# A change to a kernel

A Trainium2 kernel in raw Bass. Each change is traced through the code before it is run; then its result is given, and at the end why.

## The inputs

From the reference program:

~~~python
kernel_name = 'mk_xattn_seq_d1_seqx_r8_237627'
_drawn_inputs = setup_inputs
def setup_inputs(seed: int=0):
    np.random.seed(seed)
    _w = jnp.asarray
    def _rec_inputs():
        import jax
        import jax.numpy as jnp
        _rk = jax.random.key(seed)
        x = -0.0002928 + 1 * jax.random.normal(jax.random.fold_in(_rk, 1), (64, 64, 256), jnp.float32)
        _lenS = 64 - jax.random.randint(jax.random.fold_in(_rk, 7), (64,), 0, max(1, 64 // 4) + 1, jnp.int32)
        _lenS2 = 64 - jax.random.randint(jax.random.fold_in(_rk, 8), (64,), 0, max(1, 64 // 4) + 1, jnp.int32)
        _ctx_2048P = jax.random.normal(jax.random.fold_in(_rk, 11), (64, 16, 256), jnp.float32)
        _ctx_2048c = jax.random.dirichlet(jax.random.fold_in(_rk, 511), 0.3 * jnp.ones((16,), jnp.float32), (64, 64))
        _ctx_2048t = jnp.einsum('bsk,bkd->bsd', _ctx_2048c, _ctx_2048P)
        _ctx_2048t = _ctx_2048t * jax.lax.rsqrt(jnp.mean(jnp.square(_ctx_2048t)) + 1e-12) * 0.953939
        ctx_2048 = -1.39393e-06 + 0.999914 * (_ctx_2048t + 0.3 * jax.random.normal(jax.random.fold_in(_rk, 611), (64, 64, 256), jnp.float32))
        return (x, ctx_2048)
    x, ctx_2048 = _rec_inputs()
    def _L0_xattn_setup():
        import jax, jax.numpy as jnp
        import numpy as np
        N, C, S, S2, H, CTX = (4, 64, 256, 256, 8, 64)
        EPS = 1e-05
        key = jax.random.key(seed)
        ks = jax.random.split(key, 6)
        sd = lambda fan: 1.0 / np.sqrt(fan)
        return {'input': jax.random.normal(ks[0], (N, C, S), jnp.float32), 'context': jax.random.normal(ks[1], (N, CTX, S2), jnp.float32), 'gamma': jnp.ones((C,), jnp.float32), 'beta': jnp.zeros((C,), jnp.float32), 'Wq': jax.random.normal(ks[2], (C * H, C), jnp.float32) * sd(C), 'bq': jnp.zeros((C * H,), jnp.float32), 'Wkv': jax.random.normal(ks[3], (C * H * 2, CTX), jnp.float32) * sd(CTX), 'bkv': jnp.zeros((C * H * 2,), jnp.float32), 'Wo': jax.random.normal(ks[4], (C, C * H), jnp.float32) * sd(C * H), 'bo': jnp.zeros((C,), jnp.float32)}
    _L0_xattn_all = _L0_xattn_setup()
    _L0_xattn_in = {k: v for k, v in _L0_xattn_all.items() if k in ('gamma', 'beta', 'Wq', 'bq', 'Wkv', 'bkv', 'Wo', 'bo')}
    del _L0_xattn_all
    return {'x': x, 'ctx_2048': ctx_2048, 'L0_xattn_gamma': _L0_xattn_in['gamma'], 'L0_xattn_beta': _L0_xattn_in['beta'], 'L0_xattn_Wq': _L0_xattn_in['Wq'], 'L0_xattn_bq': _L0_xattn_in['bq'], 'L0_xattn_Wkv': _L0_xattn_in['Wkv'], 'L0_xattn_bkv': _L0_xattn_in['bkv'], 'L0_xattn_Wo': _L0_xattn_in['Wo'], 'L0_xattn_bo': _L0_xattn_in['bo']}
def setup_inputs(seed=0):
    import zlib
    import numpy as np
    out = dict(_drawn_inputs(seed))
    spreads = {'L0_xattn_gamma': (1.0, 0.2),
     'L0_xattn_beta': (0.0, 0.1),
     'L0_xattn_bq': (0.0, 0.1),
     'L0_xattn_bkv': (0.0, 0.1),
     'L0_xattn_bo': (0.0, 0.1)}
    factors = {}
    for name, (base, spread) in spreads.items():
        noise = np.random.default_rng([zlib.crc32(name.encode()), seed]).standard_normal(out[name].shape)
        drawn = base * np.exp(spread * noise) if base else spread * noise
        out[name] = jnp.asarray(drawn.astype(out[name].dtype))
    for name, factor in factors.items():
        out[name] = (out[name] * factor).astype(out[name].dtype)
    return out
~~~

## The kernel

This version passes the check below. Parts that the changes do not touch are left out, as marked.

~~~python
from contextlib import ExitStack
import concourse.bass as bass
from concourse import mybir
F32 = mybir.dt.float32
F32R = mybir.dt.float32r
ALU = mybir.AluOpType
ACT = mybir.ActivationFunctionType
AX = mybir.AxisListType
B, C, S = 64, 64, 256
K, CK = 256, 64
H = 8
EPS = 1e-5
SCALE = float(C) ** -0.5
PS = 2
NPAIR = B // PS
UNITS = PS * H
# ... lines 17 to 55 stand in the diff
    def shift(self, n):
        return Pair(self.j, self.c + n)
    def exists(self):
        return not isinstance(self.j, int) or 0 <= self.c < NPAIR
    def first(self):
        return isinstance(self.j, int) and self.c == 0
    def parity(self):
        return self.c % 2
    def count(self, per_pair, k):
        return self.j * (2 * per_pair) + (per_pair * self.c + k)
    def dma_count(self, k):
        return self.j * 16 + 16 * (self.c // 2 + k)
    def rows(self):
        return self.j * (2 * PS) + PS * self.c
def of_step(pair, item):
    return (pair.shift(item // UNITS), item % UNITS)
def work(pair, order):
    for at, kind, item in in_order(order):
        owner = pair.shift(-int(at // UNITS))
        if owner.exists():
            yield kind, item, owner
def wait(eng, sem, value):
    if not isinstance(value, int) or value > 0:
        eng.wait_ge(sem, value)
def on_both_halves(vector):
    return vector.unsqueeze(0).broadcast_to([2, C])
# ... lines 82 to 84 left out
    with eng.Fori(0, (NPAIR - 2) // 2) as j:
        steps(Pair(j, 1))
        steps(Pair(j, 2))
    steps(Pair(0, NPAIR - 1))
    steps(Pair(0, NPAIR))
def build(nc, x, ctx, gamma, beta, Wq, bq, Wkv, bkv, Wo, bo, out):
    stack = ExitStack()
    with stack:
        def sb(name, shape, dt=F32):
            return stack.enter_context(nc.sbuf_tensor(name, shape, dt))
        def pb(name, shape):
            return stack.enter_context(nc.psum_tensor(name, shape, F32))
        def sem(name):
            return stack.enter_context(nc.semaphore(name))
        wq2 = sb("wq2", [128, HP, 2, C])
        wk = sb("wk", [128, HP, CK])
        wv2 = sb("wv2", [128, HP, 2, CK])
        wo = sb("wo", [C, H * C])
        bq_col = sb("bq_col", [128, HP])
        bv_col = sb("bv_col", [128, HP])
        bo2 = sb("bo2", [128, 1])
        gamma2 = sb("gamma2", [128, 1])
        beta_col = sb("beta_col", [C, 1])
# ... lines 108 to 121 stand in the diff
        minus_half = sb("minus_half", [128, PS])
        x2 = [sb(f"x2_{i}", [128, PS, S]) for i in range(2)]
        c2 = [sb(f"c2_{i}", [128, PS, K]) for i in range(2)]
        x_res = [sb(f"x_res_{i}", [128, S]) for i in range(2)]
        moments = sb("moments", [128, PS, 6])
        mean_var = sb("mean_var", [128, PS, 2])
        mean = sb("mean", [128, PS])
        centred = sb("centred", [128, PS])
        squared = sb("squared", [128, PS])
        spread = sb("spread", [128, PS])
# ... lines 132 to 151 stand in the diff
        qk_loaded = sem("qk_loaded")
        weights_loaded = sem("weights_loaded")
        x_loaded = [sem(f"x_loaded_{i}") for i in range(2)]
        c_loaded = [sem(f"c_loaded_{i}") for i in range(2)]
        x_res_loaded = [sem(f"x_res_loaded_{i}") for i in range(2)]
        y_free = [sem(f"y_free_{i}") for i in range(2)]
        consts_ready = sem("consts_ready")
        w_mm = sem("w_mm")
        w_act = sem("w_act")
        w_dve = sem("w_dve")
        moments_ready = sem("moments_ready")
        mean_var_ready = sem("mean_var_ready")
        mean_summed = sem("mean_summed")
        centred_ready = sem("centred_ready")
        squared_ready = sem("squared_ready")
        spread_ready = sem("spread_ready")
        var_summed = sem("var_summed")
# ... lines 169 to 182 stand in the diff
        recip_ready = sem("recip_ready")
        probs_ready = sem("probs_ready")
        probs_turned = sem("probs_turned")
        probs_t_act = sem("probs_t_act")
        probs_t_dve = sem("probs_t_dve")
        values_summed = sem("values_summed")
        values_ready = sem("values_ready")
        attended = sem("attended")
        y_ready = sem("y_ready")
        ACT_EVACS = [u for u in range(UNITS) if u not in DVE_EVACS]
        def probs_t_wait(eng, pair, unit):
            if unit in DVE_EVACS:
                order = sorted(DVE_EVACS)
                wait(eng, probs_t_dve, pair.count(len(order), order.index(unit) + 1))
            else:
                wait(eng, probs_t_act, pair.count(len(ACT_EVACS), ACT_EVACS.index(unit) + 1))
        qk_weights = [(gamma2[:, :], on_both_halves(gamma))] + [
            (wq2[:, :, i, :], Wq.rearrange("(p r) c -> r p c", r=128)) for i in range(2)]
        out_weights = [(wo[:, :], Wo), (bv_col[:, :], bkv[H * C:2 * H * C].rearrange("(p r) -> r p", r=128)),
                       (bo2[:, :], on_both_halves(bo))]
        k_weights = [(wk[:, :, :], Wkv[0:H * C, :].rearrange("(p r) c -> r p c", r=128))]
        v_weights = [(beta_col[:, :], beta.unsqueeze(1)), (bq_col[:, :], bq.rearrange("(p r) -> r p", r=128))] + [
            (wv2[:, :, i, :], Wkv[H * C:2 * H * C, :].rearrange("(p r) c -> r p c", r=128)) for i in range(2)]
        QK_DMAS = len(qk_weights) + len(k_weights)
        OTHER_DMAS = len(out_weights) + len(v_weights)
        def load_weights(eng, weights, loaded):
            for dst, src in weights:
                eng.dma_start(dst, src, allow_slow_non_contiguous=True).then_inc(loaded, 16)
        block = stack.enter_context(nc.Block())
        @block.sync
        def _(sync):
            def load_x(pair, row):
                p = pair.parity()
                src = x[bass.ds(row, PS), :, :].rearrange("s c q -> c s q")
                for half in range(2):
                    sync.dma_start(x2[p][64 * half:64 * half + 64, :, :], src).then_inc(x_loaded[p], 16)
            def load_c(pair, row):
                p = pair.parity()
                src = ctx[bass.ds(row, PS), :, :].rearrange("s c q -> c s q")
                for half in range(2):
                    sync.dma_start(c2[p][64 * half:64 * half + 64, :, :], src).then_inc(c_loaded[p], 16)
            load_x(Pair(0, 0), 0)
            for p in range(2):
                sync.sem_inc(y_free[p], 16)
            load_weights(sync, k_weights, qk_loaded)
            load_c(Pair(0, 0), 0)
            load_weights(sync, v_weights, weights_loaded)
            load_x(Pair(0, 1), 2)
            load_c(Pair(0, 1), 2)
# ... lines 232 to 266 stand in the diff
                steps(Pair(j, 1))
                steps(Pair(j, 2))
            for c in range(NPAIR - 3, NPAIR + 1):
                steps(Pair(0, c))
            for p in range(2):
                sync.wait_ge(y_free[p], 16 * (NPAIR // 2 + 1))
        @block.tensor
        def _(pe):
            def query_key_products():
# ... lines 276 to 282 stand in the diff
                for p in range(HP):
                    mm = pe.transpose(turned[0][:, C * p:C * p + C], wo[:, 128 * p:128 * p + 128], ident[0:64, 0:64])
                mm.then_inc(w_mm, 1)
                pe.wait_ge(w_act, 3)
                for p in range(HP):
                    pe.matmul(turned[1][:, p:p + 1], qk[0:64, 2 * p:2 * p + 2, :], beta_col[:, :], start=True, stop=True)
                for p in range(HP):
                    for r in (0, 64):
# ... lines 291 to 300 stand in the diff
                                   wv2[r:r + 64, h // 2, :, :], wo_t2[r:r + 64, h // 2, 0, :], start=True, stop=True)
                mm.then_inc(w_mm, 1)
                for p in range(HP):
# ... lines 304 to 345 stand in the diff
                if owner.exists():
                    probs_t_wait(pe, owner, v)
                for kt in range(KT):
                    for qt in range(QT):
# ... lines 350 to 383 stand in the diff
                wait(pe, spread_ready, pair.count(1, 1))
                pe.matmul(misc[:, PS:2 * PS], ones[:, :], spread[:, :], start=True, stop=True
                          ).then_inc(var_summed, 1)
            def steps(pair):
                for kind, item, owner in work(pair, PE_ORDER):
                    if kind == "proj" and owner.first():
                        if item == 0:
# ... lines 391 to 404 stand in the diff
                        sum_spreads(owner)
            pe.wait_ge(consts_ready, 4)
            walk(pe, steps)
        @block.scalar
        def _(act):
            def query_key_steps():
                act.wait_ge(qk_loaded, 16 * QK_DMAS)
# ... lines 412 to 426 stand in the diff
                    act.copy(u_t[:, i::2, :], turned[i][:, 0:HP * C].rearrange("r (p c) -> r p c", p=HP)
                             ).then_inc(w_act, 1)
            def copy_turned(pair, unit):
# ... lines 430 to 466 stand in the diff
                        copy_turned(owner, item)
                    else:
                        copy_values(owner, item)
            load_weights(act, qk_weights, qk_loaded)
            load_weights(act, out_weights, weights_loaded)
            walk(act, steps)
        @block.vector
        def _(dve):
            def query_key_steps():
# ... lines 476 to 523 stand in the diff
                for s in range(PS):
                    dve.bn_stats(moments[:, s, :], x2[p][:, s, :]).then_inc(moments_ready, 1)
            def channel_mean_var(pair):
                for s in range(PS):
                    dve.bn_aggr(mean_var[:, s, :], moments[:, s, :]).then_inc(mean_var_ready, 1)
            def channel_spread(pair):
                wait(dve, mean_summed, pair.count(1, 1))
                dve.tensor_copy(mean[:, :], misc[:, 0:PS]).then_inc(centred_ready, 1)
                dve.tensor_tensor(centred[:, :], mean_var[:, :, 0], misc[:, 0:PS], ALU.subtract
                                  ).then_inc(centred_ready, 1)
                wait(dve, centred_ready, pair.count(2, 2))
                dve.tensor_tensor(squared[:, :], centred[:, :], centred[:, :], ALU.mult).then_inc(squared_ready, 1)
                wait(dve, squared_ready, pair.count(1, 1))
                dve.tensor_tensor(spread[:, :], squared[:, :], mean_var[:, :, 1], ALU.add).then_inc(spread_ready, 1)
            def sample_variance(pair):
                wait(dve, var_summed, pair.count(1, 1))
                dve.tensor_scalar(variance[:, :], misc[:, PS:2 * PS], EPS, None, ALU.add).then_inc(variance_ready, 1)
# ... lines 541 to 573 stand in the diff
                        row_max(owner, item)
                    elif kind == "recip":
                        reciprocal(owner, item)
                    elif kind == "moments":
                        channel_moments(owner)
                        wait(dve, moments_ready, owner.count(2, 2))
                    elif kind == "mean_var":
                        channel_mean_var(owner)
                    elif kind == "spread":
                        channel_spread(owner)
                    elif kind == "sample_var":
# ... lines 585 to 592 stand in the diff
        @block.gpsimd
        def _(pool):
            pool.memset(ident[:, :], 0.0).then_inc(consts_ready, 1)
            pool.memset(ones[:, :], 1.0 / 128).then_inc(consts_ready, 1)
            pool.memset(minus_half[:, :], -0.5).then_inc(consts_ready, 1)
            pool.wait_ge(consts_ready, 3)
            pool.affine_select(out=ident[:, :], in_=ident[:, :], compare_op=ALU.not_equal, fill=1.0, base=0,
                               pattern=[[-1, 128]], channel_multiplier=1).then_inc(consts_ready, 1)
            def divide(pair, unit):
                wait(pool, recip_ready, pair.count(UNITS, unit + 1))
                p = probs[:, unit % PROBS, :, :]
                pool.tensor_tensor(p, p, recip[:, unit, :].unsqueeze(2).broadcast_to([128, QT, K]), ALU.mult
                                   ).then_inc(probs_ready, 1)
# ... lines 606 to 641 stand in the diff
    import numpy as np
    import concourse.bacc as bacc
    from concourse.bass_utils import run_bass_kernel_spmd
    nc = bacc.Bacc("TRN2", target_bir_lowering=False, num_devices=1)
    arrays, args = {}, []
    for name in _INS:
        a = np.ascontiguousarray(inputs[name])
        arrays[f"in_{name}"] = a
        args.append(nc.dram_tensor(f"in_{name}", a.shape, mybir.dt.from_np(a.dtype), kind="ExternalInput").ap())
    args.append(nc.dram_tensor("out", (B, C, S), F32, kind="ExternalOutput").ap())
    build(nc, *args)
    r = run_bass_kernel_spmd(nc, [arrays], core_ids=[0])
    return r.results[0]["out"]
~~~

## The check

Each version is built for the chip and then run in the instruction-level simulator with its race detector on. The run must end, and the outputs must be finite and agree with the reference within bounds. A version can fail by a data race, a semaphore race, a deadlock, NaN or inf, wrong values, a read of memory that it has not written, or a refusal by the build. The simulator fills memory that was never written with NaN and refuses most reads of bytes that still belong to an earlier tile.

## Change 1, to the kernel above

~~~diff
--- before.py
+++ after.py
@@ -17,39 +17,41 @@
 QT = S // 128
 KT = K // 128
 HP = H // 2
-FILL_BANKS = 4
+FILL_PAIRS = 2
 PT_BANKS = 2
 PROBS = 8
 PROBS_T = 8
 DVE_EVACS = frozenset(range(0, UNITS, 2))
 def every(kind, at, count, distance=1.0):
     return [(at + distance * i, kind, i) for i in range(count)]
-PROJ, VALUES, DISTANCE = -8.57, -4.16, 1.87
-PE_ORDER = (every("scores", -3.69, UNITS) + every("proj", PROJ, HP, 4) + every("turn", 1.26, UNITS)
-            + every("attend", 4.1, H, PS) + every("values", VALUES, PS * KT, DISTANCE)
+STEPS = UNITS // 2
+SCORES, PROJ, VALUES = -4.4, -9.2, -6.3
+PE_ORDER = (every("scores", SCORES, STEPS, 2) + every("proj", PROJ, HP // 2, 4) + every("turn", 1.26, UNITS)
+            + every("attend", 6.1, HP, 4) + every("values", VALUES, KT, 4)
             + [(-13.42, "mean", 0), (-11.99, "var", 0)])
-ACT_ORDER = (every("t_hi", PROJ + 0.21, HP, 4) + every("exp", -2.39, UNITS)
+ACT_ORDER = (every("t_even", PROJ + 0.4, HP // 2, 4) + every("exp", -2.39, UNITS)
              + [work for work in every("copy", 1.27, UNITS) if work[2] not in DVE_EVACS]
-             + every("values", VALUES + 0.38, PS * KT, DISTANCE))
-DVE_ORDER = (every("t_lo", PROJ + 1.08, HP, 4) + every("max", -3.24, UNITS) + every("recip", -1.98, UNITS)
+             + every("values", VALUES + 0.5, KT, 4))
+DVE_ORDER = (every("t_odd", PROJ + 0.6, HP // 2, 4) + every("max", -3.24, UNITS) + every("recip", -1.98, UNITS)
              + [work for work in every("copy", 0.93, UNITS) if work[2] in DVE_EVACS]
              + [(-15.75, "moments", 0), (-14.01, "mean_var", 0), (-13.2, "spread", 0),
-                (-12.47, "sample_var", 0), (-11.46, "norm", 0), (-7.73, "c_hi", 0), (18.63, "result", 0)])
-POOL_ORDER = every("divide", -1.67, UNITS) + [(-12.79, "root", 0), (-11.54, "x_lo", 0), (-7.21, "c_lo", 0)]
-SYNC_ORDER = (every("t_hi", PROJ + 0.21 + 0.5, HP, 4) + every("t_lo", PROJ + 1.08 + 1.0, HP, 4)
-              + [(-11.46 + 1.0, "load_x", 0), (-7.21 + 2.0, "load_c", 0), (8.5, "residual", 0),
-                 (18.63 + 1.0, "store", 0)])
+                (-12.47, "sample_var", 0), (-11.46, "norm", 0), (20.63, "result", 0)])
+POOL_ORDER = every("divide", -1.67, UNITS) + [(-12.79, "root", 0)]
+SYNC_ORDER = [(-11.46 + 1.0, "load_x", 0), (SCORES + 2 * STEPS - 0.5, "load_c", 0), (10.5, "residual", 0),
+              (20.63 + 1.0, "store", 0)]
 def in_order(order):
     return sorted(order, key=lambda work: work[0] % UNITS)
 _kinds = [_kind for _, _kind, _ in in_order(DVE_ORDER)]
 assert _kinds[(_kinds.index("moments") + 1) % len(_kinds)] != "mean_var"
-FILLS = [(_kind, _item, _at) for _at, _kind, _item in in_order(PE_ORDER) if _kind in ("scores", "proj")]
+FILLS = [(_kind, _item, _at) for _at, _kind, _item in in_order(PE_ORDER) if _kind in ("scores", "proj", "values")]
 NFILL = len(FILLS)
-assert NFILL % FILL_BANKS == 0
+assert NFILL % FILL_PAIRS == 0
 def fill_of(kind, item):
     return [f[:2] for f in FILLS].index((kind, item))
-def bank_of(kind, item):
-    return fill_of(kind, item) % FILL_BANKS
+def banks_of(kind, item):
+    return fill_of(kind, item) % FILL_PAIRS
+def unit_of(head, sample):
+    return 4 * (head // 2) + 2 * sample + head % 2
 class Pair:
     def __init__(self, j, c):
         self.j, self.c = j, c
@@ -108,14 +110,10 @@
         gamma_scaled = sb("gamma_scaled", [128, 1])
         qk = sb("qk", [128, H, CK])
         qk_gamma = sb("qk_gamma", [128, H, CK])
-        w_straight = sb("w_straight", [128, H, CK], F32R)
-        w_crossed = sb("w_crossed", [128, H, CK], F32R)
         d_part = sb("d_part", [128, HP])
         d_col = sb("d_col", [128, HP])
         wo_t2 = sb("wo_t2", [128, HP, 2, C])
         u_t = sb("u_t", [128, H, C])
-        u_straight = sb("u_straight", [128, H, C], F32R)
-        u_crossed = sb("u_crossed", [128, H, C], F32R)
         out_bias = sb("out_bias", [128, 1])
         ident = sb("ident", [128, 128])
         ones = sb("ones", [128, 128])
@@ -132,20 +130,15 @@
         variance = sb("variance", [128, PS])
         rstd = sb("rstd", [128, PS])
         xhat = [sb(f"xhat_{i}", [128, PS, S]) for i in range(2)]
-        x_stack = [sb(f"x_stack_{i}", [128, PS, S], F32R) for i in range(2)]
-        c_straight = [sb(f"c_straight_{i}", [128, PS, K], F32R) for i in range(2)]
-        c_crossed = [sb(f"c_crossed_{i}", [128, PS, K], F32R) for i in range(2)]
         values = [sb(f"values_{i}", [128, PS, KT, H, C]) for i in range(2)]
-        t_up = sb("t_up", [128, HP, PS, S], F32R)
-        t_low = sb("t_low", [128, HP, PS, S], F32R)
-        t_stack = sb("t_stack", [128, H, PS, S], F32R)
+        t = sb("t", [128, HP, PS, S])
         neg_max = sb("neg_max", [128, UNITS, QT])
         denom = sb("denom", [128, UNITS, QT])
         recip = sb("recip", [128, UNITS, QT])
         probs = sb("probs", [128, PROBS, QT, K])
         probs_t = sb("probs_t", [128, PROBS_T, KT, S])
         y = [sb(f"y_{i}", [128, S]) for i in range(2)]
-        fill = [pb(f"fill_{i}", [128, 512]) for i in range(FILL_BANKS)]
+        fill = [pb(f"fill_{i}", [128, 2, 512]) for i in range(FILL_PAIRS)]
         turned = [pb(f"turned_{i}", [128, 512]) for i in range(PT_BANKS)]
         out_bank = pb("out_bank", [128, 512])
         misc = pb("misc", [128, 512])
@@ -169,14 +162,9 @@
         variance_ready = sem("variance_ready")
         rstd_ready = sem("rstd_ready")
         xhat_ready = sem("xhat_ready")
-        x_hi_ready = sem("x_hi_ready")
-        x_stack_ready = sem("x_stack_ready")
-        c_hi_ready = sem("c_hi_ready")
-        c_lo_ready = sem("c_lo_ready")
         projected = sem("projected")
-        t_hi_ready = sem("t_hi_ready")
-        t_lo_ready = sem("t_lo_ready")
-        t_stacked = [sem(f"t_stacked_{i}") for i in range(HP)]
+        t_even_ready = sem("t_even_ready")
+        t_odd_ready = sem("t_odd_ready")
         scored = sem("scored")
         max_ready = sem("max_ready")
         exp_ready = sem("exp_ready")
@@ -232,35 +220,24 @@
             def steps(pair):
                 rows = {}
                 for kind, item, owner in work(pair, SYNC_ORDER):
-                    if kind not in ("t_hi", "t_lo"):
-                        row = (owner.shift(2) if kind.startswith("load") else owner).rows()
-                        rows[kind] = row if isinstance(row, int) else sync.snap(row)
+                    row = (owner.shift(2) if kind.startswith("load") else owner).rows()
+                    rows[kind] = row if isinstance(row, int) else sync.snap(row)
                 for kind, item, owner in work(pair, SYNC_ORDER):
                     p = owner.parity()
                     if kind == "load_x" and owner.shift(2).exists():
                         wait(sync, xhat_ready, owner.count(2, 2))
                         load_x(owner.shift(2), rows[kind])
                     elif kind == "load_c" and owner.shift(2).exists():
-                        wait(sync, c_lo_ready, owner.count(2, 2))
+                        wait(sync, scored, owner.count(STEPS, STEPS))
                         load_c(owner.shift(2), rows[kind])
                     elif kind == "residual":
-                        wait(sync, attended, owner.count(H, 1 - H))
+                        wait(sync, attended, owner.count(HP, 1 - HP))
                         sync.dma_start(x_res[p][:, :], x[bass.ds(rows[kind], PS), :, :].rearrange("s c q -> (s c) q")
                                        ).then_inc(x_res_loaded[p], 16)
                     elif kind == "store":
                         wait(sync, y_ready, owner.count(1, 1))
                         sync.dma_start(out[bass.ds(rows[kind], PS), :, :].rearrange("s c q -> (s c) q"),
                                        y[p][:, :]).then_inc(y_free[p], 16)
-                    elif kind == "t_hi":
-                        wait(sync, t_hi_ready, owner.count(HP, item + 1))
-                        for o in range(2):
-                            sync.dma_start(t_stack[0:64, 2 * item + o, :, :].bitcast(F32),
-                                           t_up[64 * o:64 * o + 64, item, :, :].bitcast(F32)).then_inc(t_stacked[item], 16)
-                    elif kind == "t_lo":
-                        wait(sync, t_lo_ready, owner.count(HP, item + 1))
-                        for o in range(2):
-                            sync.dma_start(t_stack[64:128, 2 * item + o, :, :].bitcast(F32),
-                                           t_low[64 * o:64 * o + 64, item, :, :].bitcast(F32)).then_inc(t_stacked[item], 16)
             for c in (-1, 0):
                 steps(Pair(0, c))
             with sync.Fori(0, (NPAIR - 4) // 2) as j:
@@ -276,7 +253,7 @@
                 pe.wait_ge(qk_loaded, 16 * QK_DMAS)
                 for h in range(H):
                     r = 64 * (h % 2)
-                    mm = pe.matmul(fill[h % 2][:, CK * (h // 2):CK * (h // 2) + CK],
+                    mm = pe.matmul(fill[0][:, h % 2, CK * (h // 2):CK * (h // 2) + CK],
                                    wq2[r:r + 64, h // 2, :, :], wk[r:r + 64, h // 2, :], start=True, stop=True)
                 mm.then_inc(w_mm, 1)
                 pe.wait_ge(weights_loaded, 16 * OTHER_DMAS)
@@ -291,10 +268,10 @@
                         mm = pe.matmul(turned[1][r:r + 64, HP + p:HP + p + 1], wk[r:r + 64, p, :],
                                        bq_col[r:r + 64, p:p + 1], start=True, stop=True)
                 mm.then_inc(w_mm, 1)
-                pe.wait_ge(w_dve, 4)
+                pe.wait_ge(w_dve, 1)
             def output_value_products():
-                pe.wait_ge(w_act, 6)
-                pe.wait_ge(w_dve, 6)
+                pe.wait_ge(w_act, 5)
+                pe.wait_ge(w_dve, 3)
                 for h in range(H):
                     r = 64 * (h % 2)
                     mm = pe.matmul(turned[h % 2][:, C * (h // 2):C * (h // 2) + C],
@@ -304,42 +281,60 @@
                     mm = pe.matmul(out_bank[:, 0:1], wo_t2[:, p, :, :], bv_col[:, p:p + 1],
                                    start=(p == 0), stop=(p == HP - 1))
                 mm.then_inc(w_mm, 1)
-            def free_bank(pair, k):
-                k -= FILL_BANKS
+            def free_banks(pair, k):
+                k -= FILL_PAIRS
                 if k < 0:
                     pair, k = pair.shift(-1), k + NFILL
                 kind, item, step = FILLS[k]
                 owner = pair.shift(-int(step // UNITS))
                 if owner.exists():
                     if kind == "scores":
-                        wait(pe, exp_ready, owner.count(UNITS, item + 1))
+                        wait(pe, exp_ready, owner.count(UNITS, 2 * item + 2))
+                    elif kind == "proj":
+                        wait(pe, t_even_ready, owner.count(HP // 2, item + 1))
+                        wait(pe, t_odd_ready, owner.count(HP // 2, item + 1))
                     else:
-                        wait(pe, t_lo_ready, owner.count(HP, item + 1))
-            def scores(pair, v, bank):
-                h, s, p = v // PS, v % PS, pair.parity()
+                        wait(pe, values_ready, owner.count(KT, item + 1))
+            def scores(pair, step, banks):
+                hp, s, p = step // PS, step % PS, pair.parity()
                 for qt in range(QT):
-                    lhs = t_stack[:, h, s, 128 * qt:128 * qt + 128]
-                    dst = bank[:, K * qt:K * qt + K]
-                    pe.matmul(dst, lhs, c_straight[p][:, s, :], start=True, stop=False)
-                    mm = pe.matmul(dst, lhs, c_crossed[p][:, s, :], start=False, stop=True)
+                    for o in range(2):
+                        r = 64 * o
+                        mm = pe.matmul(banks[:, o, K * qt:K * qt + K], t[r:r + 64, hp, s, 128 * qt:128 * qt + 128],
+                                       c2[p][r:r + 64, s, :], start=True, stop=True)
                 mm.then_inc(scored, 1)
-            def project(pair, hp, bank):
-                xs = x_stack[pair.parity()][:, :, :]
-                pe.matmul(bank[:, :], w_straight[:, 2 * hp:2 * hp + 2, :], xs, start=True, stop=False)
-                pe.matmul(bank[:, :], w_crossed[:, 2 * hp:2 * hp + 2, :], xs, start=False, stop=True).then_inc(projected, 1)
-            def fill_bank(pair, kind, item, owner):
+            def project(pair, i, banks):
+                for o in range(2):
+                    r = 64 * o
+                    hp = 2 * i + o
+                    mm = pe.matmul(banks[:, o, :], qk_gamma[r:r + 64, 2 * hp:2 * hp + 2, :],
+                                   xhat[pair.parity()][r:r + 64, :, :], start=True, stop=True)
+                mm.then_inc(projected, 1)
+            def make_values(pair, kt, banks):
+                for s in range(PS):
+                    r = 64 * s
+                    mm = pe.matmul(banks[:, s, :], c2[pair.parity()][r:r + 64, s, 128 * kt:128 * kt + 128],
+                                   u_t[r:r + 64, :, :], start=True, stop=True)
+                mm.then_inc(values_summed, 1)
+            def fill_banks(pair, kind, item, owner):
                 k = fill_of(kind, item)
-                free_bank(pair, k)
+                free_banks(pair, k)
+                banks = fill[k % FILL_PAIRS]
                 if kind == "scores":
+                    if item % (2 * PS) == 0:
+                        wait(pe, t_even_ready, owner.count(HP // 2, item // (2 * PS) + 1))
+                        wait(pe, t_odd_ready, owner.count(HP // 2, item // (2 * PS) + 1))
+                    scores(owner, item, banks)
+                elif kind == "proj":
                     if item == 0:
-                        wait(pe, c_lo_ready, owner.count(2, 2))
-                    if item % (2 * PS) == 0:
-                        wait(pe, t_stacked[item // (2 * PS)], owner.count(64, 64))
-                    scores(owner, item, fill[k % FILL_BANKS])
+                        wait(pe, xhat_ready, owner.count(2, 2))
+                    project(owner, item, banks)
                 else:
                     if item == 0:
-                        wait(pe, x_stack_ready, owner.count(1, 1))
-                    project(owner, item, fill[k % FILL_BANKS])
+                        wait(pe, c_loaded[owner.parity()], owner.dma_count(1) * 2)
+                        if owner.first():
+                            pe.wait_ge(w_act, 7)
+                    make_values(owner, item, banks)
             def turn_probs(pair, unit):
                 wait(pe, probs_ready, pair.count(UNITS, unit + 1))
                 owner, v = of_step(pair, unit - PT_BANKS)
@@ -350,34 +345,22 @@
                         mm = pe.transpose(turned[unit % PT_BANKS][:, S * kt + 128 * qt:S * kt + 128 * qt + 128],
                                           probs[:, unit % PROBS, qt, 128 * kt:128 * kt + 128], ident[:, :])
                 mm.then_inc(probs_turned, 1)
-            def attend(pair, h):
-                units = [PS * h + s for s in range(PS)]
-                for unit in units:
+            def attend(pair, hp):
+                for unit in range(4 * hp, 4 * hp + 4):
                     probs_t_wait(pe, pair, unit)
-                if h == 0:
-                    wait(pe, values_ready, pair.count(PS * KT, PS * KT))
+                if hp == 0:
+                    wait(pe, values_ready, pair.count(KT, KT))
                     wait(pe, y_ready, pair.count(1, 0))
-                for kt in range(KT):
-                    for s in range(PS):
-                        mm = pe.matmul(out_bank[64 * s:64 * s + 64, 0:S], values[pair.parity()][:, s, kt, h, :],
-                                       probs_t[:, units[s] % PROBS_T, kt, :],
-                                       start=(h == 0 and kt == 0), stop=(h == H - 1 and kt == KT - 1))
+                for h in (2 * hp, 2 * hp + 1):
+                    for kt in range(KT):
+                        for s in range(PS):
+                            mm = pe.matmul(out_bank[64 * s:64 * s + 64, 0:S], values[pair.parity()][:, s, kt, h, :],
+                                           probs_t[:, unit_of(h, s) % PROBS_T, kt, :],
+                                           start=(h == 0 and kt == 0), stop=(h == H - 1 and kt == KT - 1))
                 mm.then_inc(attended, 1)
-            def make_values(pair, i):
-                s, kt = i // KT, i % KT
-                if i == 0:
-                    wait(pe, c_lo_ready, pair.count(2, 2))
-                    wait(pe, variance_ready, pair.count(1, 1))
-                    if pair.first():
-                        pe.wait_ge(w_dve, W_DVE)
-                else:
-                    wait(pe, values_ready, pair.count(PS * KT, i))
-                lhs = c_straight[pair.parity()][:, s, 128 * kt:128 * kt + 128]
-                pe.matmul(misc[:, :], lhs, u_straight[:, :, :], start=True, stop=False)
-                pe.matmul(misc[:, :], lhs, u_crossed[:, :, :], start=False, stop=True).then_inc(values_summed, 1)
             def sum_means(pair):
                 wait(pe, mean_var_ready, pair.count(2, 2))
-                wait(pe, values_ready, pair.count(PS * KT, 0))
+                wait(pe, variance_ready, pair.count(1, 0))
                 pe.matmul(misc[:, 0:PS], ones[:, :], mean_var[:, :, 0], start=True, stop=True
                           ).then_inc(mean_summed, 1)
             def sum_spreads(pair):
@@ -391,14 +374,12 @@
                             query_key_products()
                         elif item == 1:
                             output_value_products()
-                    if kind in ("scores", "proj"):
-                        fill_bank(pair, kind, item, owner)
+                    if kind in ("scores", "proj", "values"):
+                        fill_banks(pair, kind, item, owner)
                     elif kind == "turn":
                         turn_probs(owner, item)
                     elif kind == "attend":
                         attend(owner, item)
-                    elif kind == "values":
-                        make_values(owner, item)
                     elif kind == "mean":
                         sum_means(owner)
                     else:
@@ -412,15 +393,13 @@
                 act.mul(gamma_scaled[:, :], gamma2[:, :], SCALE).then_inc(w_act, 1)
                 act.wait_ge(w_mm, 1)
                 for i in range(2):
-                    act.copy(qk[:, i::2, :], fill[i][:, 0:HP * CK].rearrange("r (p c) -> r p c", p=HP)
+                    act.copy(qk[:, i::2, :], fill[0][:, i, 0:HP * CK].rearrange("r (p c) -> r p c", p=HP)
                              ).then_inc(w_act, 1)
-                act.wait_ge(w_dve, 1)
-                act.copy(w_crossed[:, :, :], qk_gamma[:, :, :]).then_inc(w_act, 1)
                 act.wait_ge(w_mm, 2)
                 for i in range(2):
                     act.copy(wo_t2[:, :, i, :], turned[0][:, 0:HP * C].rearrange("r (p c) -> r p c", p=HP)
                              ).then_inc(w_act, 1)
-                act.wait_ge(w_dve, 6)
+                act.wait_ge(w_dve, 3)
             def output_value_steps():
                 act.wait_ge(w_mm, 4)
                 for i in range(2):
@@ -430,37 +409,38 @@
                 wait(act, probs_turned, pair.count(UNITS, unit + 1))
                 owner, older = of_step(pair, unit - PROBS_T)
                 if owner.exists():
-                    wait(act, attended, owner.count(H, older // PS + 1))
+                    wait(act, attended, owner.count(HP, older // (2 * PS) + 1))
                 act.copy(probs_t[:, unit % PROBS_T, :, :], turned[unit % PT_BANKS][:, :]
                          ).then_inc(probs_t_act, 1)
             def exponentials(pair, unit):
-                bank = fill[bank_of("scores", unit)]
+                bank = fill[banks_of("scores", unit // 2)][:, unit % 2, :]
                 wait(act, max_ready, pair.count(UNITS, unit + 1))
                 wait(act, probs_turned, pair.count(UNITS, unit + 1 - PROBS))
                 for qt in range(QT):
                     ins = act.activation(probs[:, unit % PROBS, qt, :], bank[:, K * qt:K * qt + K], ACT.Exp,
                                          bias=neg_max[:, unit, qt:qt + 1], accum_out=denom[:, unit, qt:qt + 1])
                 ins.then_inc(exp_ready, 1)
-            def t_hi(pair, hp):
-                wait(act, projected, pair.count(HP, hp + 1))
+            def t_even(pair, i):
+                wait(act, projected, pair.count(HP // 2, i + 1))
                 if pair.shift(-1).exists():
-                    wait(act, scored, pair.shift(-1).count(UNITS, 2 * PS * (hp + 1)))
-                act.activation(t_up[:, hp, :, :], fill[bank_of("proj", hp)][:, :], ACT.Identity,
-                               bias=d_col[:, hp:hp + 1]).then_inc(t_hi_ready, 1)
-            def copy_values(pair, i):
-                wait(act, values_summed, pair.count(PS * KT, i + 1))
-                if i == 0:
-                    wait(act, attended, pair.count(H, -H))
-                act.copy(values[pair.parity()][:, i // KT, i % KT, :, :], misc[:, :]).then_inc(values_ready, 1)
+                    wait(act, scored, pair.shift(-1).count(STEPS, 2 * PS * (i + 1)))
+                act.activation(t[:, 2 * i, :, :], fill[banks_of("proj", i)][:, 0, :], ACT.Identity,
+                               bias=d_col[:, 2 * i:2 * i + 1]).then_inc(t_even_ready, 1)
+            def copy_values(pair, kt):
+                wait(act, values_summed, pair.count(KT, kt + 1))
+                if kt == 0:
+                    wait(act, attended, pair.count(HP, -HP))
+                act.copy(values[pair.parity()][:, :, kt, :, :], fill[banks_of("values", kt)][:, :, :]
+                         ).then_inc(values_ready, 1)
             def steps(pair):
                 for kind, item, owner in work(pair, ACT_ORDER):
-                    if kind == "t_hi" and owner.first():
+                    if kind == "t_even" and owner.first():
                         if item == 0:
                             query_key_steps()
                         elif item == 1:
                             output_value_steps()
-                    if kind == "t_hi":
-                        t_hi(owner, item)
+                    if kind == "t_even":
+                        t_even(owner, item)
                     elif kind == "exp":
                         exponentials(owner, item)
                     elif kind == "copy":
@@ -476,48 +456,35 @@
                 dve.wait_ge(w_act, 3)
                 dve.tensor_scalar(qk_gamma[:, :, :], qk[:, :, :], gamma_scaled[:, 0:1], None, ALU.mult
                                   ).then_inc(w_dve, 1)
-                dve.wait_ge(w_dve, 1)
-                dve.tensor_copy(w_straight[:, :, :], qk_gamma[:, :, :]).then_inc(w_dve, 1)
-                dve.wait_ge(w_dve, 2)
-                dve.wait_ge(w_act, 4)
-                for w, r in ((w_straight, 64), (w_crossed, 0)):
-                    dve.tensor_tensor(w[r:r + 64, :, :], qk_gamma[r:r + 64, :, :], w[r:r + 64, :, :].bitcast(F32),
-                                      ALU.subtract).then_inc(w_dve, 1)
                 dve.wait_ge(w_mm, 3)
                 dve.tensor_scalar(d_part[:, :], turned[1][:, 0:HP], SCALE, None, ALU.mult).then_inc(w_dve, 1)
-                dve.wait_ge(w_dve, 5)
+                dve.wait_ge(w_dve, 2)
                 dve.scalar_tensor_tensor(out=d_col[:, :], in0=turned[1][:, HP:2 * HP], scalar=SCALE, in1=d_part[:, :],
                                          op0=ALU.mult, op1=ALU.add).then_inc(w_dve, 1)
             def output_value_steps():
-                dve.wait_ge(w_act, 8)
-                dve.tensor_copy(u_straight[:, :, :], u_t[:, :, :]).then_inc(w_dve, 1)
-                dve.tensor_copy(u_crossed[:, :, :], u_t[:, :, :]).then_inc(w_dve, 1)
-                dve.wait_ge(w_dve, 8)
-                for u, r in ((u_straight, 64), (u_crossed, 0)):
-                    dve.tensor_tensor(u[r:r + 64, :, :], u_t[r:r + 64, :, :], u[r:r + 64, :, :].bitcast(F32),
-                                      ALU.subtract).then_inc(w_dve, 1)
                 dve.wait_ge(w_mm, 5)
                 dve.tensor_tensor(out_bias[:, :], out_bank[:, 0:1], bo2[:, :], ALU.add).then_inc(w_dve, 1)
             def copy_turned(pair, unit):
                 wait(dve, probs_turned, pair.count(UNITS, unit + 1))
                 owner, older = of_step(pair, unit - PROBS_T)
                 if owner.exists():
-                    wait(dve, attended, owner.count(H, older // PS + 1))
+                    wait(dve, attended, owner.count(HP, older // (2 * PS) + 1))
                 dve.tensor_copy(probs_t[:, unit % PROBS_T, :, :], turned[unit % PT_BANKS][:, :]
                                 ).then_inc(probs_t_dve, 1)
             def row_max(pair, unit):
-                wait(dve, scored, pair.count(UNITS, unit + 1))
+                wait(dve, scored, pair.count(STEPS, unit // 2 + 1))
                 dve.tensor_reduce(neg_max[:, unit, :],
-                                  fill[bank_of("scores", unit)][:, :].rearrange("p (t k) -> p t k", t=QT),
+                                  fill[banks_of("scores", unit // 2)][:, unit % 2, :].rearrange("p (t k) -> p t k", t=QT),
                                   AX.X, ALU.max, negate=True).then_inc(max_ready, 1)
             def reciprocal(pair, unit):
                 wait(dve, exp_ready, pair.count(UNITS, unit + 1))
                 dve.reciprocal(recip[:, unit, :], denom[:, unit, :]).then_inc(recip_ready, 1)
-            def t_lo(pair, hp):
-                wait(dve, t_hi_ready, pair.count(HP, hp + 1))
-                dve.scalar_tensor_tensor(out=t_low[:, hp, :, :], in0=fill[bank_of("proj", hp)][:, :], scalar=d_col[:, hp:hp + 1],
-                                         in1=t_up[:, hp, :, :].bitcast(F32), op0=ALU.add, op1=ALU.subtract
-                                         ).then_inc(t_lo_ready, 1)
+            def t_odd(pair, i):
+                wait(dve, projected, pair.count(HP // 2, i + 1))
+                if pair.shift(-1).exists():
+                    wait(dve, scored, pair.shift(-1).count(STEPS, 2 * PS * (i + 1)))
+                dve.tensor_scalar(t[:, 2 * i + 1, :, :], fill[banks_of("proj", i)][:, 1, :], d_col[:, 2 * i + 1:2 * i + 2],
+                                  None, ALU.add).then_inc(t_odd_ready, 1)
             def channel_moments(pair):
                 p = pair.parity()
                 wait(dve, x_loaded[p], pair.dma_count(1) * 2)
@@ -541,33 +508,28 @@
             def normalise(pair):
                 wait(dve, rstd_ready, pair.count(1, 1))
                 if not isinstance(pair.j, int) or pair.c > 1:
-                    wait(dve, projected, pair.count(HP, -HP))
+                    wait(dve, projected, pair.count(HP // 2, -(HP // 2)))
                 for s in range(PS):
                     dve.tensor_scalar(xhat[pair.parity()][:, s, :], x2[pair.parity()][:, s, :], mean[:, s:s + 1], rstd[:, s:s + 1],
                                       ALU.subtract, ALU.mult).then_inc(xhat_ready, 1)
-                wait(dve, xhat_ready, pair.count(2, 2))
-                dve.tensor_copy(x_stack[pair.parity()][:, :, :], xhat[pair.parity()][:, :, :]).then_inc(x_hi_ready, 1)
-            def context_hi(pair):
-                p = pair.parity()
-                wait(dve, c_loaded[p], pair.dma_count(1) * 2)
-                dve.tensor_copy(c_straight[p][0:64, :, :], c2[p][0:64, :, :]).then_inc(c_hi_ready, 1)
-                dve.tensor_copy(c_crossed[p][64:128, :, :], c2[p][64:128, :, :]).then_inc(c_hi_ready, 1)
             def result(pair):
                 p = pair.parity()
-                wait(dve, attended, pair.count(H, H))
+                wait(dve, attended, pair.count(HP, HP))
+                if pair.first():
+                    dve.wait_ge(w_dve, 4)
                 wait(dve, x_res_loaded[p], pair.dma_count(1))
                 wait(dve, y_free[p], pair.dma_count(1))
                 dve.scalar_tensor_tensor(out=y[p][:, :], in0=out_bank[:, 0:S], scalar=out_bias[:, 0:1], in1=x_res[p][:, :],
                                          op0=ALU.add, op1=ALU.add).then_inc(y_ready, 1)
             def steps(pair):
                 for kind, item, owner in work(pair, DVE_ORDER):
-                    if kind == "t_lo" and owner.first():
+                    if kind == "t_odd" and owner.first():
                         if item == 0:
                             query_key_steps()
                         elif item == 1:
                             output_value_steps()
-                    if kind == "t_lo":
-                        t_lo(owner, item)
+                    if kind == "t_odd":
+                        t_odd(owner, item)
                     elif kind == "copy":
                         copy_turned(owner, item)
                     elif kind == "max":
@@ -585,8 +547,6 @@
                         sample_variance(owner)
                     elif kind == "norm":
                         normalise(owner)
-                    elif kind == "c_hi":
-                        context_hi(owner)
                     else:
                         result(owner)
             walk(dve, steps)
@@ -606,36 +566,13 @@
             def inverse_root(pair):
                 wait(pool, variance_ready, pair.count(1, 1))
                 pool.tensor_tensor(rstd[:, :], variance[:, :], minus_half[:, :], ALU.pow).then_inc(rstd_ready, 1)
-            def x_lo(pair):
-                wait(pool, x_hi_ready, pair.count(1, 1))
-                half = x_stack[pair.parity()][64:128, :, :]
-                pool.tensor_tensor(half, xhat[pair.parity()][64:128, :, :], half.bitcast(F32), ALU.subtract).then_inc(x_stack_ready, 1)
-            def context_lo(pair):
-                p = pair.parity()
-                wait(pool, c_hi_ready, pair.count(2, 2))
-                pool.tensor_tensor(c_straight[p][64:128, :, :], c2[p][64:128, :, :],
-                                   c_crossed[p][64:128, :, :].bitcast(F32), ALU.subtract).then_inc(c_lo_ready, 1)
-                wait(pool, c_lo_ready, pair.count(2, 1))
-                pool.tensor_tensor(c_crossed[p][0:64, :, :], c2[p][0:64, :, :],
-                                   c_straight[p][0:64, :, :].bitcast(F32), ALU.subtract).then_inc(c_lo_ready, 1)
             def steps(pair):
-                done = None
                 for kind, item, owner in work(pair, POOL_ORDER):
-                    if kind in ("x_lo", "c_lo") and done:
-                        wait(pool, probs_ready, done[0].count(UNITS, done[1] + 1))
                     if kind == "divide":
                         divide(owner, item)
-                        done = owner, item
-                    elif kind == "root":
+                    else:
                         inverse_root(owner)
-                    elif kind == "x_lo":
-                        x_lo(owner)
-                        wait(pool, x_stack_ready, owner.count(1, 1))
-                    else:
-                        context_lo(owner)
-                        wait(pool, c_lo_ready, owner.count(2, 2))
             walk(pool, steps)
-W_DVE = 11
 _INS = ["x", "ctx_2048", "L0_xattn_gamma", "L0_xattn_beta", "L0_xattn_Wq", "L0_xattn_bq", "L0_xattn_Wkv",
         "L0_xattn_bkv", "L0_xattn_Wo", "L0_xattn_bo"]
 def kernel(**inputs):
~~~

### Trace

1. The diff, in order.
 - Constants: `FILL_BANKS` 4 becomes `FILL_PAIRS` 2, `STEPS` is 8, and every engine order is redrawn. The `c_hi`, `x_lo`, `c_lo`, `t_hi` and `t_lo` entries go. `FILLS` now includes values.
 - Tensors: the F32R split operands (`w_*`, `u_*`, `x_stack`, `c_*`, `t_*`) go. A single F32 `t` arrives, and `fill` becomes 2 x [128,2,512] PSUM.
 - Semaphores: `t_even_ready` and `t_odd_ready` replace the split chain.
 - Sync: the t DMAs go. `load_c` waits on `scored`, and residual on `attended` in units of HP.
 - PE: startup counts, `free_banks`, `scores`, `project`, `make_values` into `fill`, `attend` by head pair, and the waits in `sum_means`.
 - ACT and DVE: startup steps, `t_even`, `t_odd`, `copy_values`, the tail of `normalise`, and a `w_dve` wait in `result`.
 - Pool: only divide and root remain.

2. PSUM: two fills of 4 KiB are 4 banks, `turned` takes 2, `out_bank` 1 and `misc` 1, which is 8 banks of 2 KiB. Each matmul writes at most 512 fp32 in one bank: `banks[:, o, :]` or `banks[:, s, :]`. Do the two row tiles (r = 0 and 64) share a bank? In `scores`, `project` and `make_values` the second index follows r, so each row tile has its own bank. The Trainium skill's PSUM page forbids two row tiles in one bank at once, and this layout avoids that.

3. Data meaning. `t` holds partition 64*o+ck for head 2*hp+o. Score step hp*2+s writes half o, so its unit is 4*hp+2*s+o, which is `unit_of`. `row_max` and `exponentials` read `fill[...][:, unit % 2, :]` with `unit // 2`, which agrees. `u_t` is written on all 128 partitions by `act.copy(u_t[:, i::2, :], ...)`, so `u_t[64:128]` exists for s = 1.

4. Startup counts. `w_act`: `gamma_scaled` 1, two `qk` copies to 3, two `wo_t2` copies to 5, two `u_t` copies to 7. `w_dve`: `qk_gamma` 1, `d_part` 2, `d_col` 3, `out_bias` 4. The constants 5, 3, 7 and 4 in the waits match these totals.

5. PE order, positions modulo 16. Proj at -9.2 and -5.2 gives 6.8 and 10.8. Values at -6.3 and -2.3 gives 9.7 and 13.7. All four have `at // UNITS` = -1, so they belong to pair c+1. The step with c = -1 therefore serves pair 0: proj 0, then values 0, then proj 1.

6. Can values 0 of pair 0 run there? Its code is `wait(pe, c_loaded[...], ...)`, then `if owner.first(): pe.wait_ge(w_act, 7)`. The 6th and 7th increments are the `u_t` copies in ACT's `output_value_steps`, which starts with `act.wait_ge(w_mm, 4)`.

7. Who takes `w_mm` to 4? `query_key_products` gives three increments: after the qk products, after the `wo` transposes, and after the bias products. The next is in `output_value_products`, called under `if kind == "proj" and owner.first()` at `item == 1`, that is at position 10.8.

8. So PE at 9.7 waits for `w_act` >= 7. ACT can bring it only to 5, since `query_key_steps` ends there and `output_value_steps` waits for `w_mm` 4. The fourth `w_mm` increment stands behind the blocked wait in PE's own stream. Does any other increment reach `w_act`? The printed startup code has only gamma, qk, `wo_t2` and `u_t`, and the total of 7 needed by the wait is exactly these. Each engine issues its own stream in order, so a wait there holds everything after it. The cycle closes on pair 0 whatever the timing. The old code waited with `values` at -4.16, after proj 1 at -4.57; the new -6.3 precedes -5.2.

9. A second look at the steady order. Fills sort as s3, s4, s5, p0, s6, s7, v0, p1, s0, s1, v1, s2; the index parity picks the bank pair. Then s6 (index 4, position 7.6) reuses the banks of s5 and waits for `exp_ready` 12, meaning exp of unit 11.

10. On ACT, exp 11 is at -2.39+11 = 8.61, behind copy 7 at 1.27+7 = 8.27. Copy 7 waits for `probs_turned` 8, that is turn 7 on PE at 8.26, which follows s6 at 7.6. That is another cycle, PE to ACT to PE, all in one pair. It would stop pair 0 in step c = 0 if the engines got that far. Likewise v0 at 9.7 needs exp 13 at 10.61, behind copy 9 at 10.27, which needs turn 9 at 10.26.

11. The remaining places, briefly.
 - `load_c` waits for all 8 scores of pair c. PE's values matmuls of that pair come earlier, and MATMULs complete in program order, so `c2` reuse is covered.
 - `t` reuse waits for `scored` 4*(i+1) of the previous pair, covering steps 4i to 4i+3, exactly the users of hp 2i and 2i+1.
 - `xhat` reuse waits for `projected` 2c-2, all of pair c-2.
 - `misc` for the next mean waits for `variance_ready`, after its last reader.
 - The copies into `probs_t` wait for `attended` `older // 4 + 1`, whose attend reads that whole group.

12. Weighing: no race or value fault appears in the printed code, and every operand is F32, with separate banks per row tile in `scores`, `project` and `make_values`. The first fault met is the startup cycle of steps 6 to 8: PE waits for `w_act` 7 before issuing the products on which it depends. It is certain on every schedule; the cycle of step 10 lies behind it. The forecast is that the run stops with engines waiting on each other.

Verdict before the run: it deadlocks (chance of passing: 3 in 100).

### Result

The version failed with a data race.

~~~text
RaceCondition: Single-core race (core 0)
READ(d_col) without proper synchronization with prior op WRITE(d_col) which is DVE instruction #14, but this READ is only synchronized with DVE instructions through #13.
Prior Instruction I-1753 : DVE TensorScalarPtr wait:S[w_dve]>=2 out=[dt.float32@d_col_set:[[4, 128], [1, 4]]] in=[dt.float32@turned_1_set+4:[[512, 128], [1, 4]], 0.125, dt.float32@d_part_set:[[4, 128], [1, 4]]] op0=AluOpType.mult reverse0=False op1=AluOpType.add reverse1=False apply_transpose=False is_tensor_scalar_addr=False is_scalar_tensor_tensor=True is_tensor_tensor_scan=False negate_second_output=False  update:S[w_dve]++1
Current Instruction I-1755 : DVE TensorScalarPtr wait:S[projected]>=1 out=[dt.float32@t_set+512:[[2048, 128], [1, 512]]] in=[dt.float32@fill_1_set+512:[[1024, 128], [1, 512]], dt.float32@d_col_set+1:[[4, 128], [1, 1]]] op0=AluOpType.add reverse0=False op1=AluOpType.bypass reverse1=False apply_transpose=False is_tensor_scalar_addr=False is_scalar_tensor_tensor=False is_tensor_tensor_scan=False negate_second_output=False  update:S[t_odd_ready]++1
~~~

## Trying a fix

DVE I-1753 (#14) writes `d_col` as the third `w_dve` increment; its printed wait, 2, covers only `qk_gamma` and `d_part`. DVE I-1755 is `t_odd` 0: it reads `d_col` after `projected` 1, which orders DVE only through #13. The old `t_lo` waited on `t_hi_ready`, behind ACT's `wait_ge(w_dve, 6)`; the change cut that chain. One `w_dve` 3 wait after the write covers every `t_odd`; ACT already has one.

The cycles of steps 8 and 10 remain. With scores at -3.3, s6 (8.7) follows turn 7 (8.26) and exp 11 (8.61). With values at -2.3, v0 follows p1 and its startup products, so s0 precedes v0 and must itself wait for `c_loaded`.

~~~diff
--- before.py
+++ after.py
@@ -26,5 +26,5 @@
     return [(at + distance * i, kind, i) for i in range(count)]
 STEPS = UNITS // 2
-SCORES, PROJ, VALUES = -4.4, -9.2, -6.3
+SCORES, PROJ, VALUES = -3.3, -9.2, -2.3
 PE_ORDER = (every("scores", SCORES, STEPS, 2) + every("proj", PROJ, HP // 2, 4) + every("turn", 1.26, UNITS)
             + every("attend", 6.1, HP, 4) + every("values", VALUES, KT, 4)
@@ -322,4 +322,6 @@
                 banks = fill[k % FILL_PAIRS]
                 if kind == "scores":
+                    if item == 0:
+                        wait(pe, c_loaded[owner.parity()], owner.dma_count(1) * 2)
                     if item % (2 * PS) == 0:
                         wait(pe, t_even_ready, owner.count(HP // 2, item // (2 * PS) + 1))
@@ -462,4 +464,5 @@
                 dve.scalar_tensor_tensor(out=d_col[:, :], in0=turned[1][:, HP:2 * HP], scalar=SCALE, in1=d_part[:, :],
                                          op0=ALU.mult, op1=ALU.add).then_inc(w_dve, 1)
+                dve.wait_ge(w_dve, 3)
             def output_value_steps():
                 dve.wait_ge(w_mm, 5)
~~~

The wait orders the `d_col` write before its reader. Each bank reuse now follows its release: s0 at -3.3 after exp 15 of the previous pair at -3.39, s1 at -1.3 after exp 1 at -1.39. At startup p1 takes fill 0 and s0 waits for both evacuations of p0. Values 1 is copied at 2.2, before attend 0 at 6.1. The narrow margins and left-out startup lines are the risk; a pass is likely. Chance of passing: 82 in 100.

The patched version passed the check.

The pass confirms that the patched lines together leave no reported race and no deadlock. No run tested the `w_dve` wait or the new positions alone, nor was the patched version run on a chip. The patch cures the fault. Scores, values and `load_c` (11.1 to 12.2) come later in the order. The `c_loaded` wait in the values branch is now redundant.

One attribution above needs correcting. `projected` 1 itself carries only `qk_gamma` (#12), through PE's `pe.wait_ge(w_dve, 1)`. DVE is ordered through #13, `d_part`, by I-1753's own wait for `w_dve` 2.

## Why change 1 failed

Queue order on VectorE does not make a result visible to the next instruction; the reader needs a wait, direct or through another engine, that covers the write's completion, or an explicit drain. The Trainium skill's VectorE page says that a `[P,1]` result used by the next operation as its per-partition scalar was read stale on trn2. A chip is therefore exposed, although the `projected` wait may delay the read enough; not run.

The trace in hindsight. Step 4 counted rightly but stopped short. It closed on "The constants 5, 3, 7 and 4 in the waits match these totals" without asking which engine waits on each. The 3 is awaited by ACT and, later, by PE in `output_value_products`, never by DVE before `t_odd`. The removed `t_hi_ready` wait and the `d_col[:, 2 * i + 1:2 * i + 2]` operand that `t_odd` still reads showed it.

Step 12 ranked the deadlock as the first fault met. Proj 0 at 6.8 precedes values 0 at 9.7 on PE, so `t_odd` 0 can issue before that blockage. The cycles of steps 8 and 10 do follow from the printed code, though no run shows them; the positions in the patched version break both.

Step 12's "no race" also missed proj 1 of the first pair: two fills back is s7 of a nonexistent pair, so `free_banks` skips proj 0's readers of `fill[1]`. In the failing order proj 1 stands behind the blocked wait of values 0, so no run shows this race. In the patched version proj 1 takes `fill[0]`, and s0, the next user of `fill[1]`, waits for both readers.

To carry over. When a change drops a wait on another engine's result, list what that wait ordered indirectly, including same-engine writes such as a per-partition scalar, and find a completion wait for each before its first read.
